# A change to a kernel

A Trainium2 kernel in Tile. Each change is traced through the code before it is run; then its result is given, and at the end why.

## The inputs

From the reference program:

~~~python
kernel_name = 'mk_gnn_resnorm_d2_gnn_r8_4030f5'
~~~

The reference program's inputs, by name, type and shape:

~~~text
x: float32 [12500, 32]
src: int32 [400000]
dst: int32 [400000]
edge_attr_16: float32 [400000, 16]
edge_attr_3: float32 [400000, 3]
L0_gnn_g1: float32 [32, 160]
L0_gnn_mu1: float32 [5, 3]
L0_gnn_sigma1: float32 [5, 3]
L0_gnn_root1: float32 [32, 32]
L0_gnn_b1: float32 [32]
L0_gnn_gam1: float32 [32]
L0_gnn_bet1: float32 [32]
L0_gnn_g2: float32 [32, 160]
L0_gnn_mu2: float32 [5, 3]
L0_gnn_sigma2: float32 [5, 3]
L0_gnn_root2: float32 [32, 32]
L0_gnn_b2: float32 [32]
L0_gnn_gam2: float32 [32]
L0_gnn_bet2: float32 [32]
L0_gnn_gs: float32 [32, 32]
L0_gnn_mus: float32 [1, 3]
L0_gnn_sigmas: float32 [1, 3]
L0_gnn_roots: float32 [32, 32]
L0_gnn_bs: float32 [32]
L0_gnn_gams: float32 [32]
L0_gnn_bets: float32 [32]
L1_gnn_Wf1: float32 [80, 64]
L1_gnn_bf1: float32 [64]
L1_gnn_Wf2: float32 [64, 64]
L1_gnn_bf2: float32 [64]
L1_gnn_Wn1: float32 [64, 64]
L1_gnn_bn1: float32 [64]
L1_gnn_Wn2: float32 [64, 32]
L1_gnn_bn2: float32 [32]
~~~

## The kernel

This version passes the check below. Parts that the changes do not touch are left out, as marked.

~~~python
from contextlib import ExitStack
import concourse.bass as bass
import concourse.tile as tile
from concourse import mybir
from concourse.bass import ds
from concourse.masks import make_identity
from concourse._compat import with_exitstack
F32 = mybir.dt.float32
F16 = mybir.dt.float16
F8 = mybir.dt.float8e4
I32 = mybir.dt.int32
AF = mybir.ActivationFunctionType
ALU = mybir.AluOpType
AX = mybir.AxisListType
ET = mybir.EngineType
PSUM = bass.MemoryType.PSUM
P = 128
NN = 12500
NE = 400000
NT = 98
NP = NT * P
NWIN = NP + P
NCOL = NE // P
NCH = 105
JC = 30
CB = [c * NCOL // NCH for c in range(NCH + 1)]
NG = 49
BB = [0, 1] + list(range(5, NCH + 1, 5))
NB = len(BB) - 1
BW = 5 * JC
MC = 7
NM = NCH // MC
SL = NG * P
PAY = 77
BIG = 1.0e6
LP = 690
OFF = 5
HL = 8
BT = 14
NBT = NT // BT
DONE = object()
def run(*gens):
    gens = [g for g in gens if g is not None]
    while gens:
        gens = [g for g in gens if next(g, DONE) is not DONE]
def batch_of(c):
    b = max(k for k in range(NB) if BB[k] <= c)
    return b, (c - BB[b]) * JC
def few(gen, n, after=0):
    for _ in range(after):
        yield
    for _ in range(n):
        if next(gen, DONE) is DONE:
            return
        yield
@with_exitstack
def gnn_kernel(ctx: ExitStack, tc: tile.TileContext, I, out, dbg=None):
    nc = tc.nc
    dbg = dbg or {}
    nch = dbg.get("nch", NCH)
    cp = ctx.enter_context(tc.tile_pool(name="cp", bufs=1))
    def ctile(shape, dt, name, pool=None):
        return (pool or cp).tile(shape, dt, tag=name, name=name)
    scr = [nc.dram_tensor(f"scr{c}", (SL, PAY), F32).ap() for c in range(NCH)]
    sld = [nc.dram_tensor(f"sld{c}", (SL,), F16).ap() for c in range(NCH)]
    bcd = [nc.dram_tensor(f"bcd{m}", (NG, MC, P), F16).ap() for m in range(NM)]
    hot = [nc.dram_tensor(f"hot{m}", (7, P, MC, 3, 7, P), F8).ap() for m in range(NM)]
    y1d = nc.dram_tensor("y1d", (NWIN, 65), F32).ap()
    y2d = nc.dram_tensor("y2d", (NWIN, 32), F32).ap()
    hdd = nc.dram_tensor("hdd", (NWIN, 64), F32).ap()
    hsd = nc.dram_tensor("hsd", (NWIN, 65), F32).ap()
    d1d = nc.dram_tensor("d1d", (P, NT, 65), F32).ap()
    s1d = nc.dram_tensor("s1d", (NWIN, 193), F32).ap()
    s2d = nc.dram_tensor("s2d", (NWIN, 160), F32).ap()
    hd1 = nc.dram_tensor("hd1", (NP, 32), F32).ap()
    r1d = nc.dram_tensor("r1d", (P, NT, 65), F32).ap()
    x1d = nc.dram_tensor("x1d", (NWIN, 64), F16).ap()
    ident = ctile([P, P], F32, "ident")
    make_identity(nc, ident)
    ident16 = ctile([P, P], F16, "ident16")
    nc.vector.tensor_copy(ident16, ident)
    tri = ctile([P, P], F16, "tri")
    nc.gpsimd.memset(tri, 1.0)
    nc.gpsimd.affine_select(out=tri, in_=tri, compare_op=ALU.is_gt, fill=0.0, base=0,
                            pattern=[[1, P]], channel_multiplier=-1)
    iota_h = ctile([P, 256], F16, "iota_h")
    nc.gpsimd.iota(iota_h, pattern=[[1, 256]], base=1, channel_multiplier=0, allow_small_or_imprecise_dtypes=True)
    iota_p = ctile([P, 2], F32, "iota_p")
    nc.gpsimd.iota(iota_p, pattern=[[P, 2]], base=1, channel_multiplier=1, allow_small_or_imprecise_dtypes=True)
    pm = ctile([P, 1], F32, "pm")
    nc.vector.tensor_single_scalar(pm, iota_p[:, 0:1], NN - (NT - 1) * P + 0.5, op=ALU.is_lt)
    ones_r = ctile([1, P], F32, "ones_r")
    ones_m = ctile([P, P], F32, "ones_m")
    zt = ctile([P, 7 * PAY], F32, "zt")
    mmax = ctile([P, JC], F32, "mmax")
# ... lines 96 to 112 left out
    def zero_table(d):
        run(zero_parts(d))
# ... lines 115 to 153 left out
    class Conv:
# ... lines 155 to 171 left out
        def rows(self, c):
# ... lines 173 to 183 left out
            yield from self.load_sb(c)
        def last_rows(self, c):
            self.load_blk(c)
            yield
            yield from self.rows(c)
# ... lines 189 to 332 left out
    def first_conv(qp, bp, wp, pp):
# ... lines 334 to 385 left out
        def roots():
# ... lines 387 to 390 left out
            for g in range(26):
                if g < 25:
                    nt = min(4, NT - 4 * g)
                    k = 32 * nt
                    tp = pp.tile([P, P], F32, tag="misc", name=f"rt{g}", bufs=2)
                    nc.tensor.transpose(tp[:k, :], xt[:, 4 * g:4 * g + nt, :].rearrange("p t f -> p (t f)"), ident)
                    tss[g] = wp.tile([P, P], F32, tag=("ny", "nz")[g % 2], name=f"rts{g}", bufs=1)
                    nc.scalar.copy(tss[g][:k, :], tp[:k, :])
                if g > 0:
                    o = 4 * g - 4
                    nt = min(4, NT - o)
                    k = 32 * nt
                    ts = tss.pop(g - 1)
                    po = pp.tile([P, 4, 64], F32, tag="misc", name=f"ro{g}", bufs=2)
                    nc.tensor.matmul(po[:, :nt, :], ts[:k, :], wbd[:k, :nt, :], start=True, stop=True)
                    rs = ros[g % 2]
                    nc.vector.tensor_add(rs[:, :nt, 0:64], po[:, :nt, :],
                                         brow[:, None, :].to_broadcast([P, nt, 64]))
                    nc.sync.dma_start(r1d[:, o:o + nt, :], rs[:, :nt, :])
                yield
        def batch(b):
# ... lines 412 to 447 left out
            def squares(k):
                r = []
                for d in range(3):
                    i = 3 * k + d
                    sq = wp.tile([P, BW], F32, tag="sq", name=f"sq{b}_{i}", bufs=5)[:, :w]
                    nc.scalar.activation(sq, e3[:, d, :], AF.Square, bias=nmu[:, i:i + 1])
                    r.append(sq)
# ... lines 455 to 553 left out
        with tc.manual_schedule(engines={ET.PE, ET.DVE, ET.Activation, ET.SP}):
# ... lines 555 to 563 left out
            next(first)
            load_e16(0)
            run(zero_scr(0), load_wc())
# ... lines 567 to 574 left out
            next(first)
            next(first)
            run(place(0), first)
            wg = rg = xg = zg = iter(())
            us = cv.units()
            early = {ready(b) + 3: b for b in range(NBT - 1) if ready(b) < nch}
            for i in range(-2, nch + 3):
# ... lines 582 to 589 left out
                if i == -1:
                    run(xg)
# ... lines 592 to 600 left out
                run(xg if i == -2 else None,
# ... lines 602 to 611 left out
                    few(first_block(wp, pp, 2, early[i]), 10, 1) if i in early else None,
# ... lines 613 to 616 left out
                if i == 0:
                    for b in range(NBT - 1):
                        if ready(b) < nch:
                            late(ready(b), BT * P * (b + 1))
                    c = (nch - 1) // MC * MC
                    if done_blocks(c):
                        late(c, done_blocks(c) * Update.BT * P)
                if i == nch - 1:
                    unfit(wp, pp)
            for b in range(len(early), NBT):
                run(first_block(wp, pp, 2, b))
# ... lines 628 to 636 left out
    def tiles(b):
        return slice(BT * b, BT * b + BT)
# ... lines 639 to 648 left out
    def ready(b):
        return -(-BT * P * (b + 1) * NCH // NN) + 1
    def done_blocks(c):
        return min(6, NN * c // NCH // (Update.BT * P))
    class Norm:
# ... lines 654 to 659 left out
        def sums(self, pp, z, tag, bufs, name):
            k = 448 // self.n
            t = pp.tile([P, k, self.n], F32, tag=tag, name=self.name + name, bufs=bufs)
            for o in range(0, BT, k):
                nc.tensor.matmul(t, ones_m, z[:, o:o + k, :], start=o == 0, stop=o + k == BT)
# ... lines 665 to 670 left out
        def block(self, wp, pp, tag, bufs, b, z, sq):
            if b == 0:
# ... lines 673 to 675 left out
                nc.vector.tensor_scalar_mul(self.piv, self.piv, 1.0 / (BT * P))
            nc.vector.tensor_sub(z, z, self.piv[:, None, :].to_broadcast([P, BT, self.n]))
            if b == NBT - 1:
                nc.vector.tensor_scalar_mul(z[:, BT - 1, :], z[:, BT - 1, :], pm)
            nc.scalar.activation(sq, z, AF.Square)
            yield
            ts = [self.sums(pp, v, tag, bufs, f"{b}_{q}") for q, v in enumerate((z, sq))]
# ... lines 683 to 696 left out
            nc.vector.tensor_sub(self.of, bet, t)
    def first_block(wp, pp, bufs, b):
        t = tiles(b)
        z = wp.tile([P, BT, 65], F32, tag="nz", name=f"nz{b}", bufs=1)
        nc.sync.dma_start(z, r1d[:, t, :])
        y = wp.tile([P, BT, 65], F32, tag="ny", name=f"ny{b}", bufs=1)
        nc.sync.dma_start(y, nodes(y1d)[:, t, :])
        yield
        yield
        nc.vector.tensor_copy(cnt[:, t], y[:, :, 64])
        nc.vector.tensor_scalar_max(rc[:, t], cnt[:, t], 1.0)
        nc.vector.reciprocal(rc[:, t], rc[:, t])
        nc.vector.tensor_mul(y[:, :, 0:64], y[:, :, 0:64], rc[:, t, None].to_broadcast([P, BT, 64]))
        nc.vector.tensor_add(z[:, :, 0:64], z[:, :, 0:64], y[:, :, 0:64])
        yield
        yield from nm1.block(wp, pp, "misc", bufs, b, z[:, :, 0:64], y[:, :, 0:64])
        nc.sync.dma_start(d1d[:, t, :], z)
        yield
    def second_block(wp, pp, bufs, b, r2):
        t = tiles(b)
        y = wp.tile([P, BT, 32], F32, tag="ny", name=f"nw{b}", bufs=1)
        nc.sync.dma_start(y, nodes(y2d)[:, t, :])
        yield
        yield
        nc.vector.tensor_mul(y, y, rc[:, t, None].to_broadcast([P, BT, 32]))
        nc.vector.tensor_add(r2[:, t, :], r2[:, t, :], y)
        yield
        yield from nm2.block(wp, pp, "misc", bufs, b, r2[:, t, :], y)
    def second_roots(wp, pp, bufs, r2):
        for g in range(25):
            nt = min(4, NT - 4 * g)
            k, t = 32 * nt, slice(4 * g, 4 * g + nt)
            tp = pp.tile([P, P], F32, tag="misc", name=f"la{g}", bufs=bufs)
            nc.tensor.transpose(tp[:k, :], r2[:, t, :].rearrange("p t f -> p (t f)"), ident)
            yield
            ts = wp.tile([P, P], F32, tag="lts", name=f"lb{g}")
            nc.scalar.copy(ts[:k, :], tp[:k, :])
            yield
            po = pp.tile([P, 4, 32], F32, tag="misc", name=f"lo{g}", bufs=bufs)
            nc.tensor.matmul(po[:, :nt, :], ts[:k, :], rw2[:k, :nt, :], start=True, stop=True)
            yield
            nc.scalar.copy(r2[:, t, :], po[:, :nt, :])
            nc.gpsimd.tensor_add(r2[:, t, :], r2[:, t, :], b2b[:, None, :].to_broadcast([P, nt, 32]))
            yield
    def elu(pool, t, res, tag, bufs, name):
        p = pool.tile([P, BT, 32], F32, tag=tag, name=name + "p", bufs=bufs)
        n = pool.tile([P, BT, 32], F32, tag=tag, name=name + "n", bufs=bufs)
        nc.scalar.activation(n, t, AF.Relu, scale=-1.0)
        nc.scalar.activation(n, n, AF.Exp, scale=-1.0)
        nc.scalar.activation(p, t, AF.Relu)
        nc.vector.scalar_tensor_tensor(res, n, -1.0, p, op0=ALU.add, op1=ALU.add)
    def layer_norm(pool, z, tag, bufs, name):
        nt = z.shape[1]
        sh = [P, nt, 32]
# ... lines 751 to 763 stand in the diff
            t = tiles(b)
            sh = [P, BT, 32]
            v = wp.tile(sh, F32, tag="nv", name=f"hv{b}")
            nc.vector.tensor_mul(v, hs[:, t, 0:32], nm1.sc[:, None, 0:32].to_broadcast(sh))
            nc.vector.tensor_add(v, v, nm1.of[:, None, 0:32].to_broadcast(sh))
            elu(wp, v, r2[:, t, :], "ne", 4, f"h{b}")
            nc.scalar.copy(htab[:, t, 0:32], r2[:, t, :])
            nc.gpsimd.tensor_sub(htab[:, t, 32:64], r2[:, t, :], htab[:, t, 0:32])
            nc.sync.dma_start(nodes(hd1)[:, t, :], r2[:, t, :])
            yield
    def shortcut():
        for b in range(NBT):
            t = tiles(b)
            sh = [P, BT, 32]
            nc.gpsimd.tensor_mul(hs[:, t, 32:64], hs[:, t, 32:64], nm1.sc[:, None, 32:64].to_broadcast(sh))
            yield
            nc.gpsimd.tensor_add(hs[:, t, 32:64], hs[:, t, 32:64], nm1.of[:, None, 32:64].to_broadcast(sh))
            yield
    def second_conv(wp, pp, htab):
        cv = Conv(wp, pp, htab, 5, 6, False, gt2, 80, 2, y2d, False, 1, 2)
        with tc.manual_schedule(engines={ET.PE, ET.DVE, ET.Activation, ET.SP, ET.Pool}):
            nc.sync.dma_start(hs[:, tiles(0), :], d1d[:, tiles(0), :])
            cv.load_hot(0)
            cv.load_blk(0)
            nc.sync.dma_start(hs[:, tiles(1), :], d1d[:, tiles(1), :])
            for g in range(1, HL):
                cv.load_hot(g)
            for b in range(2, NBT):
                nc.sync.dma_start(hs[:, tiles(b), :], d1d[:, tiles(b), :])
            if nch > 1:
                cv.load_blk(1)
            fn = first_norm(wp, htab)
            run(few(fn, 2))
            us, lp, sp = cv.units(), second_roots(wp, pp, 3, r2), shortcut()
            early = {ready(b) + 3: b for b in range(NBT - 1) if ready(b) < nch}
            for c in range(nch + 3):
                run(few(us, 7),
                    fn if c == 0 else None,
                    cv.tail(c - 2) if 0 <= c - 2 < nch else None,
                    few(lp, max(2, 100 // max(1, nch - 1) + 1), 5) if c > 0 else None,
                    few(sp, 14 // max(1, nch - 1) + 1, 5) if c > 0 else None,
                    few(second_block(wp, pp, 3, early[c], r2), 9, 1) if c in early else None)
                if c == 0:
                    nc.sync.dma_start(x1, nodes(I["x"]))
                if c + 2 < nch:
                    cv.load_blk(c + 2)
                if 0 <= c - 3 < nch:
                    cv.put(c - 3)
            run(lp, sp)
            for b in range(len(early), NBT):
                run(second_block(wp, pp, 3, b, r2))
            nm2.scale(wp, gam2, bet2)
    def second_norm(wp, pp):
        sh = [P, BT, 32]
        for b in range(NBT):
            t = tiles(b)
            nc.gpsimd.tensor_add(hs[:, t, 32:64], hs[:, t, 32:64], nm2.of[:, None, :].to_broadcast(sh))
            v = wp.tile(sh, F32, tag="es", name=f"xv{b}", bufs=3)
            nc.vector.tensor_mul(v, r2[:, t, :], nm2.sc[:, None, :].to_broadcast(sh))
# ... lines 823 to 829 stand in the diff
            if "x1" in dbg:
                nc.sync.dma_start(nodes(dbg["x1"])[:, t, :], x1[:, t, :])
            nc.gpsimd.tensor_add(x1[:, t, :], x1[:, t, :], bn2[:, None, :].to_broadcast(sh))
    def flow(wp, pp, mp2):
        nm = (nch + MC - 1) // MC
        NU = NG * nm
        blks, bcs, wins, hots, dhs, ess, xss, tvs, vals, pds, pss, psrs, hds, blts, sps = ({} for _ in range(15))
        his = [ctile([P, MC, 129], F16, f"hi{k}", wp) for k in range(3)]
        for h in his:
            nc.vector.memset(h[:, :, 128:129], 1.0)
        wf = wp.tile([P, 2, 2, 64], F32, tag="t", name="wf", bufs=3)
        for k in range(2):
            for q in range(4):
                for h in range(2):
                    r = 32 if ((q < 2) == (k == 0)) == (h == 0) else 0
                    nc.sync.dma_start(wf[32 * q:32 * q + 32, k, h, :], I["Wf1"][r:r + 32, :])
        wfs = ctile([P, 2, 2, P], F16, "wfs", wp)
        load_bn2()
        load_update_weights()
        wv = wf.rearrange("p k h f -> p k (h f)")
        nc.vector.tensor_copy(wfs[:, 0], wv)
        nc.vector.tensor_sub(wfs[:, 1], wv, wfs[:, 0])
        def load_blk(g):
            m, s = divmod(g, NG)
            n = 4 if s % 7 == 0 else 3
            t = wp.tile([P, MC, 4, PAY], F32, tag="blk", name=f"fb{g}", bufs=3)
            blts[g] = (t, n)
            for k in range(n):
                blks[g + k] = t[:, :, k, :]
            for i in range(MC):
                nc.sync.dma_start(t[:, i, 0:n], scr[m * MC + i].rearrange("(r s) w -> r s w", s=NG)[:, s:s + n, :])
                yield
        def load_hot(g):
            m, u = divmod(g // 7, 7)
            if g // 7 % 3 < 2:
                t = wp.tile([P, MC, 3, 7, P], F8, tag="hot", name=f"fh{g}")
            else:
                t = mp2.tile([P, MC, 3, 7, P], F8, tag="r2", name=f"fh{g}")
            for k in range(7):
                hots[g + k] = t[:, :, :, k, :]
            for i in range(MC):
                nc.sync.dma_start(t[:, i], hot[m][u][:, i])
                yield
        def load_bc(g):
            m, s = divmod(g, NG)
            bcs[g] = wp.tile([P, MC, P], F16, tag="bc", name=f"fc{g}", bufs=5)
            nc.sync.dma_start(bcs[g], bcd[m][s].rearrange("c r -> (c r)").partition_broadcast(P))
        def load_win(m, i):
            if i == 0:
                wins[m] = wp.tile([P, MC, 64], F16, tag="win", name=f"fw{m}")
            nc.sync.dma_start(wins[m][:, i, :], x1d[ds(base_reg(m * MC + i, ET.SP), P), :])
        def node_hots(g):
            dhs[g] = wp.tile([P, MC, P], F16, tag="dt", name=f"fd{g}", bufs=3)
            nc.vector.tensor_scalar(dhs[g], bcs.pop(g), iota_p[:, 0:1], None, op0=ALU.is_equal)
        def edge_hots(g):
# ... lines 885 to 927 left out
                    for l in range(2):
                        nc.tensor.matmul(v, xs[:, i, :], wfs[:, l, i // 4, :], start=(l == 0), stop=(l == 1))
                nc.vector.tensor_tensor(t[:, i0:i1], pr[:, :n], blk[:, i0:i1, None, 0:64].to_broadcast([P, n, 2, 64]),
                                        op=ALU.add)
            tv = t.rearrange("p c h f -> p c (h f)")
            nc.scalar.activation(tv, tv, AF.Relu)
            tvs[g] = tv
        def split(g):
            tv, hi = tvs.pop(g), his[g % 3]
            nc.scalar.copy(hi[:, 0:MC - 1, 0:128], tv[:, 0:MC - 1])
            yield
            nc.vector.tensor_copy(hi[:, MC - 1, 0:128], tv[:, MC - 1])
            lo = wp.tile([P, MC, P], F16, tag="lo", name=f"lo{g}", bufs=3)
            nc.gpsimd.tensor_sub(lo, tv, hi[:, :, 0:128])
            vals[g] = (hi, lo)
            yield
        def sums(g):
            m, s = divmod(g, NG)
            (hi, lo), es, ht = vals.pop(g), ess.pop(g), hots.pop(g)
            if s == 0:
                pds[m] = pp.tile([P, MC, 64], F32, tag="pd", name=f"pd{m}", bufs=1)
            pd = pds[m]
            psr = pss[g] = pp.tile([P, 2, 65], F32, tag="psr", name=f"psr{g}", bufs=2)
            for i in range(MC):
                nc.tensor.matmul(pd[:, i, :], ht[:, i, 2, :], hi[:, i, 0:64], start=(s == 0 and i == 0), stop=False,
                                 skip_group_check=True)
                nc.tensor.matmul(pd[:, i, :], ht[:, i, 2, :], lo[:, i, 0:64], start=False, stop=(s == NG - 1),
                                 skip_group_check=True)
                for h in range(2):
                    nc.tensor.matmul(psr[:, h, :], es[:, i, 128 * h:128 * h + 128], hi[:, i, 64:129],
                                     start=(i == 0 and h == 0), stop=False, skip_group_check=True)
                    nc.tensor.matmul(psr[:, h, 0:64], es[:, i, 128 * h:128 * h + 128], lo[:, i, 64:128],
                                     start=False, stop=(i == MC - 1), skip_group_check=True)
            blks.pop(g)
        def pack(g):
            m, s = divmod(g, NG)
            pk = wp.tile([P, 2, 65], F32, tag="pk", name=f"pk{g}")
            nc.scalar.copy(pk, pss.pop(g))
            psrs[g] = pk
            if s == NG - 1:
                hd = wp.tile([P, MC, 64], F32, tag="hd", name=f"hd{m}")
                nc.scalar.copy(hd, pds.pop(m))
                hds[m] = hd
        def keep(g):
            s = g % NG
            v = hs[:, 2 * s:2 * s + 2, :]
            if g < NG:
                nc.gpsimd.tensor_copy(v, psrs.pop(g))
            else:
                nc.gpsimd.tensor_add(v, v, psrs.pop(g))
        with tc.manual_schedule(engines={ET.PE, ET.DVE, ET.Activation, ET.SP, ET.Pool}):
            run(load_hot(0), load_blk(0), load_blk(4))
            update_weights(wp, pp)
            second_norm(wp, pp)
            for i in range(MC):
                load_win(0, i)
            up = Update(wp, pp)
            early = done_blocks((nm - 1) * MC)
            lh, lb = iter(()), [iter(()), iter(())]
            for g in range(-8, NU + 3):
                if g > -7:
                    k = g - g % 7 + 7
                    if g % 7 == 4 and k + 7 < NU:
                        lh = load_hot(k + 7)
                    if g % 7 == 1 and 0 < k < NU:
                        lb[0] = load_blk(k)
                    if g % 7 == 5 and 0 < k < NU:
                        lb[1] = load_blk(k + 4)
                    run(few(lb[0], 2), few(lb[1], 2), few(lh, 1))
                if g + 8 < NU:
                    load_bc(g + 8)
                if 0 <= g and 7 <= g % NG < 14 and g // NG + 1 < nm:
                    load_win(g // NG + 1, g % NG - 7)
                if 0 <= g + 1 < NU:
                    pre(g + 1)
                if 0 <= g - 2 < NU:
                    pack(g - 2)
                if 0 <= g + 3 < NU:
                    rows(g + 3)
                sp = split(g + 1) if 0 <= g + 1 < NU else iter(())
                next(sp, DONE)
                if 0 <= g < NU:
                    edge_hots(g)
                if 0 <= g + 4 < NU:
                    node_hots(g + 4)
                next(sp, DONE)
                if 0 <= g - 2 < NU:
                    keep(g - 2)
                if 0 <= g - 1 < NU:
                    sums(g - 1)
                m, s = divmod(g - 4, NG)
                if m > 0 and s % 3 == 0 and s < 3 * MC:
                    put_rows(hdd, (m - 1) * MC + s // 3, hds[m - 1][:, s // 3, :])
                if 0 <= g - NU + 12 < early:
                    up.load(g - NU + 12)
            steps = up.run()
            if early:
                next(steps)
            for i in range(MC):
                put_rows(hdd, (nm - 1) * MC + i, hds[nm - 1][:, i, :])
                if early:
                    next(steps)
            for k in range(early, Update.NBK):
                up.load(k)
            run(steps)
    def load_update_weights():
        nc.sync.dma_start(wfe[0:64, :], I["Wf2"])
        nc.sync.dma_start(wfe[64:65, :], I["bf2"].rearrange("(a f) -> a f", a=1))
        nc.sync.dma_start(wn1, I["Wn1"])
        nc.sync.dma_start(bn1, I["bn1"].rearrange("(f a) -> f a", a=1))
        nc.sync.dma_start(wn2, I["Wn2"])
    def load_bn2():
        nc.sync.dma_start(bn2, I["bn2"].partition_broadcast(P))
    def update_weights(wp, pp):
        tp = pp.tile([64, 65], F32, tag="psr", name="wt", bufs=2)
        nc.tensor.transpose(tp, wfe, ident[0:65, 0:65])
        ws = wp.tile([64, 65], F32, tag="pk", name="wfet")
        nc.scalar.copy(ws, tp)
        pw = pp.tile([65, 64], F32, tag="psr", name="ww", bufs=2)
        nc.tensor.matmul(pw, ws, wn1, start=True, stop=True)
        nc.scalar.copy(wu, pw)
        for w, v in ((wu16, wu), (w216, wn2)):
            nc.scalar.copy(w[:, 0], v)
            nc.gpsimd.tensor_sub(w[:, 1], v, w[:, 0])
    class Update:
        BT = 12
        NBK = -(-NT // BT)
        NG = -(-NT // 4)
        ENDS = (5, 11, 17, 21, 24)
        def __init__(self, wp, pp):
            self.wp, self.pp = wp, pp
            self.hbt, self.hbs, self.hps, self.xps, self.xss, self.f2s, self.his, self.los = ({} for _ in range(8))
        def load(self, k):
            o, n = k * self.BT, min(self.BT, NT - k * self.BT)
            j, r = k // 6, k % 6
            if j not in self.hbt:
                self.hbt[j] = self.wp.tile([P, 6 * self.BT, 64], F32, tag="hot", name=f"hb{j}")
            self.hbs[k] = self.hbt[j][:, r * self.BT:r * self.BT + n, :]
            nc.sync.dma_start(self.hbs[k], nodes(hdd)[:, o:o + n, :])
        def prepare(self, k):
            o = k * self.BT
            v = hs[:, o:min(o + self.BT, NT), :]
            n = v.shape[1]
            nc.gpsimd.tensor_add(v[:, :, 64], v[:, :, 64], cnt[:, o:o + n])
            nc.vector.tensor_add(v[:, :, 0:64], v[:, :, 0:64], self.hbs.pop(k))
            hp = [self.wp.tile([P, self.BT, 65], F16, tag="bc", name=f"hp{k}_{l}", bufs=5) for l in range(2)]
            nc.scalar.copy(hp[0][:, 0:n], v)
            nc.gpsimd.tensor_sub(hp[1][:, 0:n], v, hp[0][:, 0:n])
            self.hps[k] = hp
        def size(self, g):
            return min(4, NT - 4 * g)
        def flip(self, g):
            nt = self.size(g)
            k, o = divmod(4 * g, self.BT)
            xp = self.pp.tile([65, 2, 4, P], F16, tag="xp", name=f"uxp{g}", bufs=3)
            for l in range(2):
                for t in range(nt):
                    nc.tensor.transpose(xp[:, l, t, :], self.hps[k][l][:, o + t, :], ident16)
            self.xps[g] = xp
        def keep(self, g):
            nt = self.size(g)
            xp = self.xps.pop(g)
            xs = self.wp.tile([65, 2, 4, P], F16, tag="es", name=f"uxs{g}", bufs=3)
            nc.scalar.copy(xs[:, 0, :nt], xp[:, 0, :nt])
            nc.vector.tensor_copy(xs[:, 1, :nt], xp[:, 1, :nt])
            self.xss[g] = xs
        def layer1(self, g):
            nt = self.size(g)
            xs = self.xss.pop(g)
            f1 = self.pp.tile([64, 4, P], F32, tag="pr", name=f"uf1{g}", bufs=2)
            for l in range(2):
                for w in range(2):
                    nc.tensor.matmul(f1[:, :nt], wu16[:, w], xs[:, l, :nt], start=(l + w == 0), stop=(l + w == 2))
            f2 = self.wp.tile([64, 4, P], F32, tag="t", name=f"uf2{g}", bufs=3)
            hi = self.wp.tile([64, 4, P], F16, tag="xs", name=f"uhi{g}", bufs=3)
            lo = self.wp.tile([64, 4, P], F16, tag="lo", name=f"ulo{g}", bufs=3)
            nc.scalar.activation(hi[:, :nt], f1[:, :nt], AF.Relu, bias=bn1)
            nc.scalar.activation(f2[:, :nt], f1[:, :nt], AF.Relu, bias=bn1)
            nc.gpsimd.tensor_sub(lo[:, :nt], f2[:, :nt], hi[:, :nt])
            self.his[g] = (hi, lo)
        def layer2(self, g):
            nt = self.size(g)
            po = self.pp.tile([P, 4, 32], F32, tag="psr", name=f"upo{g}", bufs=2)
            parts = self.his.pop(g)
            for t in range(nt):
                for l in range(2):
                    for w in range(2):
                        nc.tensor.matmul(po[:, t, :], parts[l][:, t, :], w216[:, w], start=(l + w == 0),
                                         stop=(l + w == 2))
            v = x1[:, 4 * g:4 * g + nt, :]
# ... lines 1118 to 1145 stand in the diff
        t = pp.tile([1, P], F32, tag="misc", name="uft", bufs=2)
        nc.tensor.transpose(t, m, ident)
        w = wp.tile([1, 1], F32, tag="ufw", name="ufw")
        nc.vector.tensor_reduce(w, t, axis=AX.X, op=ALU.max)
        nc.vector.tensor_single_scalar(flag, w, float(P), op=ALU.is_gt)
    def if_unfit():
        v = nc.values_load(flag[0:1, 0:1], min_val=0, max_val=1,
                           skip_runtime_bounds_check_because="the flag is a comparison's result")
        return tc.If(v > 0)
    class Any:
        def __init__(self, wp, pp):
            self.wp, self.pp = wp, pp
            self.low = ctile([P, P], F32, "low", wp)
            nc.gpsimd.memset(self.low, 1.0)
            nc.gpsimd.affine_select(out=self.low, in_=self.low, compare_op=ALU.is_gt, fill=0.0, base=0,
                                    pattern=[[-1, P]], channel_multiplier=1)
        def load(self, c):
            self.n = {}
            for k in ("src", "dst"):
                i = self.wp.tile([P, JC], I32, tag="gi" + k, name="gi" + k)
                nc.sync.dma_start(i, I[k].rearrange("p (c j) -> p c j", j=JC)[:, ds(c, 1), :]
                                  .rearrange("p a j -> p (a j)"))
                f = self.wp.tile([P, JC], F32, tag="gf" + k, name="gf" + k)
                nc.vector.tensor_copy(f, i)
                x = self.wp.tile([P, JC], F32, tag="gx" + k, name="gx" + k)
                nc.vector.tensor_scalar(x, f, 0.0, BIG, op0=ALU.is_lt, op1=ALU.mult)
                nc.vector.tensor_add(x, x, f)
                nc.vector.tensor_copy(i, x)
                self.n[k] = (f, x, i)
            self.valid = self.wp.tile([P, JC], F32, tag="gv", name="gv")
            nc.vector.tensor_single_scalar(self.valid, self.n["dst"][0], 0.0, op=ALU.is_ge)
        def rows(self, table, k, j, w, dt, tag):
            t = self.wp.tile([P, w], dt, tag=tag, name=tag)
            nc.vector.memset(t, 0.0)
            nc.gpsimd.indirect_dma_start(
                out=t, out_offset=None, in_=table,
                in_offset=bass.IndirectOffsetOnAxis(ap=self.n[k][2][:, j:j + 1], axis=0),
                bounds_check=NN - 1, oob_is_err=False)
            return t
        def weights(self, c, j, k0, nk):
            e3 = self.wp.tile([P, 3], F32, tag="ge", name="ge")
            nc.sync.dma_start(e3, I["ea3"].rearrange("p d (c j) -> p c d j", j=JC)[:, ds(c, 1), :, j]
                              .rearrange("p a d -> p (a d)"))
            d = self.wp.tile([P, nk, 3], F32, tag="gd", name="gd")
            r = slice(3 * k0, 3 * k0 + 3 * nk)
            nc.vector.tensor_add(d, e3[:, None, :].to_broadcast([P, nk, 3]),
                                 nmu[:, r].rearrange("p (k d) -> p k d", d=3))
            nc.vector.tensor_mul(d, d, d)
            nc.vector.tensor_mul(d, d, wsc[:, r].rearrange("p (k d) -> p k d", d=3))
            w = self.wp.tile([P, nk], F32, tag="gw", name="gw")
            nc.vector.tensor_reduce(w, d, axis=AX.X, op=ALU.add)
            nc.scalar.activation(w, w, AF.Exp)
            nc.vector.tensor_scalar_mul(w, w, self.valid[:, j:j + 1])
            return w
# ... lines 1200 to 1261 left out
        with tc.tile_pool(name="g2", bufs=1) as wp, tc.tile_pool(name="gp2", bufs=1, space=PSUM) as pp:
            any_ = Any(wp, pp)
            wce = ctile([16, 2, 64], F32, "wce", wp)
            wxe = ctile([64, 2, 64], F32, "wxe", wp)
            bce = ctile([1, 2, 64], F32, "bce", wp)
            for h in range(2):
                nc.sync.dma_start(wce[:, h, :], I["Wf1"][64:80, :])
                nc.sync.dma_start(wxe[32 * (1 - h):32 * (1 - h) + 32, h, :], I["Wf1"][0:32, :])
                nc.sync.dma_start(wxe[32 * h:32 * h + 32, h, :], I["Wf1"][32:64, :])
                nc.sync.dma_start(bce[:, h, :], I["bf1"].rearrange("(a f) -> a f", a=1))
            zero_table(hdd)
            zero_table(hsd)
            with tc.For_i(0, nch, 1) as c:
                any_.load(c)
                for j in range(JC):
                    x = wp.tile([P, 64], F32, tag="gx2", name="gx2")
                    for k, e in enumerate(("src", "dst")):
                        r = any_.rows(x1d, e, j, 64, F16, "gr" + e)
                        nc.vector.tensor_add(x[:, 32 * k:32 * k + 32], r[:, 0:32], r[:, 32:64])
                    xp = pp.tile([64, P], F32, tag="gxp", name="gxp")
                    nc.tensor.transpose(xp, x, ident)
                    xs = wp.tile([64, P], F32, tag="gxs", name="gxs")
                    nc.vector.tensor_copy(xs, xp)
                    e = wp.tile([16, P], F32, tag="ge16", name="ge16")
                    nc.sync.dma_start(e, I["ea16"][ds(c, 1), j // 6, 16 * (j % 6):16 * (j % 6) + 16, :]
                                      .rearrange("a k p -> (a k) p"))
                    pc = pp.tile([P, 2, 64], F32, tag="gpc", name="gpc")
                    nc.tensor.matmul(pc, e, wce, start=True, stop=False)
                    nc.tensor.matmul(pc, xs, wxe, start=False, stop=False)
                    nc.tensor.matmul(pc, ones_r, bce, start=False, stop=True)
                    v = wp.tile([P, 2, 65], F32, tag="gvv", name="gvv")
                    nc.vector.tensor_scalar_max(v[:, :, 0:64], pc, 0.0)
                    nc.vector.memset(v[:, :, 64:65], 1.0)
                    nc.vector.tensor_scalar_mul(v, v, any_.valid[:, j:j + 1])
                    any_.add(hdd, "dst", j, v[:, 0, 0:64], 64)
                    any_.add(hsd, "src", j, v[:, 1, :], 65)
            nc.sync.dma_start(hs, nodes(hsd))
    def any_update():
        with tc.tile_pool(name="g5", bufs=2) as wp, tc.tile_pool(name="gp5", bufs=1, space=PSUM) as pp:
            load_update_weights()
            update_weights(wp, pp)
            nc.vector.tensor_add(hs[:, :, 64], hs[:, :, 64], cnt)
            for t in range(NT):
                hb = wp.tile([P, 64], F32, tag="hb", name="ghb")
                nc.sync.dma_start(hb, hdd[t * P:t * P + P, :])
                nc.vector.tensor_add(hs[:, t, 0:64], hs[:, t, 0:64], hb)
                xp = pp.tile([65, P], F32, tag="xp", name="ghp")
                nc.tensor.transpose(xp, hs[:, t, :], ident)
                xs = wp.tile([65, P], F32, tag="xs", name="ghx")
                nc.vector.tensor_copy(xs, xp)
                f1 = pp.tile([64, P], F32, tag="f1", name="gf1")
                nc.tensor.matmul(f1, wu, xs, start=True, stop=True)
                f2 = wp.tile([64, P], F32, tag="f2", name="gf2")
                nc.scalar.activation(f2, f1, AF.Relu, bias=bn1)
                po = pp.tile([P, 32], F32, tag="po", name="gpo")
# ... lines 1317 to 1323 stand in the diff
        hs = ctile([P, NT, 65], F32, "hs", pool)
        xtab1 = ctile([P, NT, 64], F16, "xtab1", pool)
        wfe = ctile([65, 64], F32, "wfe", pool)
        wn1 = ctile([64, 64], F32, "wn1", pool)
        bn1 = ctile([64, 1], F32, "bn1", pool)
        wn2 = ctile([64, 32], F32, "wn2", pool)
        bn2 = ctile([P, 32], F32, "bn2", pool)
        wu = ctile([65, 64], F32, "wu", pool)
        wu16 = ctile([65, 2, 64], F16, "wu16", pool)
        w216 = ctile([64, 2, 32], F16, "w216", pool)
    x1 = hs = xtab1 = wfe = wn1 = bn1 = wn2 = bn2 = wu = wu16 = w216 = None
    cnt = ctile([P, NT], F32, "cnt")
    rc = ctile([P, NT], F32, "rc")
    nm1, nm2 = Norm(64, "n1"), Norm(32, "n2")
    flag = ctile([1, 1], I32, "flag")
    gt1 = ctile([96, 2, 64], F32, "gt1")
    gt2 = ctile([80, 2, 32], F32, "gt2")
    with tc.tile_pool(name="q1", bufs=1) as qp, tc.tile_pool(name="b1", bufs=2) as bp, \
            tc.tile_pool(name="w1", bufs=2) as wp, tc.tile_pool(name="ps1", bufs=1, space=PSUM) as pp:
        first_conv(qp, bp, wp, pp)
    with tc.tile_pool(name="mid", bufs=1) as mp:
        mid_tiles(mp)
        with tc.tile_pool(name="mid2", bufs=1) as mp2:
            r2 = ctile([P, NT, 32], F32, "r2", mp2)
            with tc.tile_pool(name="ht", bufs=1) as htp:
                htab = ctile([P, NT, 64], F16, "htab", htp)
                with tc.tile_pool(name="w2", bufs=2) as wp, tc.tile_pool(name="ps2", bufs=1, space=PSUM) as pp:
                    dump_table("y1", y1d)
                    second_conv(wp, pp, htab)
                    dump_table("h", hd1)
            dump_table("y2", y2d)
            with tc.tile_pool(name="w3", bufs=2) as wp, tc.tile_pool(name="ps3", bufs=1, space=PSUM) as pp:
                flow(wp, pp, mp2)
    with if_unfit():
        any_conv(I["x"], 6, 0, True, s1d, y1d, gt1, 96)
        dump_table("y1", y1d)
        with tc.tile_pool(name="midg", bufs=1) as mp:
            mid_tiles(mp)
            with tc.tile_pool(name="midg2", bufs=1) as mp2:
                r2 = ctile([P, NT, 32], F32, "r2", mp2)
                with tc.tile_pool(name="g3", bufs=2) as wp, tc.tile_pool(name="gp3", bufs=1, space=PSUM) as pp:
                    for b in range(NBT):
                        run(first_block(wp, pp, 2, b))
                    nm1.scale(wp, gam1, bet1)
                    nc.sync.dma_start(hs, d1d)
                    run(first_norm(wp, xtab1), shortcut())
                    dump_table("h", hd1)
                any_conv(hd1, 5, 6, False, s2d, y2d, gt2, 80)
                dump_table("y2", y2d)
                with tc.tile_pool(name="g4", bufs=2) as wp, tc.tile_pool(name="gp4", bufs=1, space=PSUM) as pp:
                    run(second_roots(wp, pp, 3, r2))
                    for b in range(NBT):
                        run(second_block(wp, pp, 3, b, r2))
                    nm2.scale(wp, gam2, bet2)
                    nc.sync.dma_start(x1, nodes(I["x"]))
# ... lines 1379 to 1404 left out
def kernel(**inputs):
    import numpy as np
    import concourse.bacc as bacc
    from concourse.bass_utils import run_bass_kernel_spmd
# ... lines 1409 to 1419 left out
~~~

## The check

Each version is built for the chip and then run in the instruction-level simulator with its race detector on. The run must end, and the outputs must be finite and agree with the reference within bounds. A version can fail by a data race, a semaphore race, a deadlock, NaN or inf, wrong values, a read of memory that it has not written, or a refusal by the build. The simulator fills memory that was never written with NaN and refuses most reads of bytes that still belong to an earlier tile. Tile gives a tile its slot at its first write; tiles of one tag take their slots in the order in which the code first writes them, while other ready work may be reordered; a deadlock over slots is found when the kernel is built.

## Change 1, to the kernel above

~~~diff
--- before.py
+++ after.py
@@ -751,13 +751,17 @@
         mean = pool.tile([P, nt], F32, tag="lmean", name=name + "m")
         nc.vector.tensor_reduce(mean, z, axis=AX.X, op=ALU.add)
         nc.vector.tensor_scalar_mul(mean, mean, 1.0 / 32)
+        yield
         nc.vector.tensor_sub(z, z, mean[:, :, None].to_broadcast(sh))
         sq = pool.tile(sh, F32, tag=tag, name=name + "q", bufs=bufs)
         nc.scalar.activation(sq, z, AF.Square)
+        yield
         var = pool.tile([P, nt], F32, tag="lvar", name=name + "v")
         nc.vector.tensor_reduce(var, sq, axis=AX.X, op=ALU.add)
         nc.vector.tensor_scalar(var, var, 1.0 / 32, 1e-5, op0=ALU.mult, op1=ALU.add)
+        yield
         r = rsqrt(pool, var, name)
+        yield
         nc.vector.tensor_mul(z, z, r[:, :, None].to_broadcast(sh))
     def first_norm(wp, htab):
         for b in range(NBT):
@@ -823,7 +827,7 @@
             nc.vector.tensor_add(v, v, hs[:, t, 32:64])
             elu(wp, v, r2[:, t, :], "t", 3, f"x{b}")
             nc.vector.tensor_add(x1[:, t, :], x1[:, t, :], r2[:, t, :])
-            layer_norm(wp, x1[:, t, :], "t", 3, f"ln1_{b}")
+            run(layer_norm(wp, x1[:, t, :], "t", 3, f"ln1_{b}"))
             nc.scalar.copy(xtab1[:, t, 0:32], x1[:, t, :])
             nc.gpsimd.tensor_sub(xtab1[:, t, 32:64], x1[:, t, :], xtab1[:, t, 0:32])
             nc.sync.dma_start(nodes(x1d)[:, t, :], xtab1[:, t, :])
@@ -1118,28 +1122,32 @@
             nc.vector.tensor_add(v, v, po[:, :nt, :])
             if g in self.ENDS:
                 i = self.ENDS.index(g)
-                finish(self.wp, 4 * self.ENDS[i - 1] + 4 if i else 0, 4 * g + nt, "t", 3)
+                self.fin = finish(self.wp, 4 * self.ENDS[i - 1] + 4 if i else 0, 4 * g + nt, "t", 3)
         def run(self):
             self.prepare(0)
-            for g in range(self.NG + 3):
-                if g % 3 == 1 and g // 3 + 1 < self.NBK:
+            self.fin = iter(())
+            for g in range(self.NG + 4):
+                if g % 3 == 0 and g // 3 + 1 < self.NBK:
                     self.prepare(g // 3 + 1)
                 if g < self.NG:
                     self.flip(g)
                 if 0 <= g - 1 < self.NG:
-                    self.layer1(g - 1)
-                if g < self.NG:
-                    self.keep(g)
-                if 0 <= g - 3 < self.NG:
-                    self.layer2(g - 3)
+                    self.keep(g - 1)
+                if 0 <= g - 2 < self.NG:
+                    self.layer1(g - 2)
+                if 0 <= g - 4 < self.NG:
+                    self.layer2(g - 4)
+                next(self.fin, DONE)
                 yield
+            run(self.fin)
             dump("hs", hs)
     def finish(wp, a, e, tag, bufs):
-        layer_norm(wp, x1[:, a:e, :], tag, bufs, f"ln2_{a}")
+        yield from layer_norm(wp, x1[:, a:e, :], tag, bufs, f"ln2_{a}")
         f = min(e, NT - 1)
         nc.sync.dma_start(out[a * P:f * P, :].rearrange("(t p) f -> p t f", p=P), x1[:, a:f, :])
         if e == NT:
             nc.sync.dma_start(out[f * P:NN, :], x1[0:NN - f * P, f, :])
+        yield
     def unfit(wp, pp):
         m = wp.tile([P, 1], F32, tag="late", name="ufm")
         nc.vector.tensor_reduce(m, mmax, axis=AX.X, op=ALU.max)
@@ -1317,7 +1325,7 @@
                 nc.tensor.matmul(po, f2, wn2, start=True, stop=True)
                 nc.vector.tensor_add(x1[:, t, :], x1[:, t, :], po)
             for a in range(0, NT, BT):
-                finish(wp, a, a + BT, "sq", 2)
+                run(finish(wp, a, a + BT, "sq", 2))
     def mid_tiles(pool):
         nonlocal x1, hs, xtab1, wfe, wn1, bn1, wn2, bn2, wu, wu16, w216
         x1 = ctile([P, NT, 32], F32, "x1", pool)
~~~

### Trace

1. The diff, hunk by hunk.
 - `layer_norm`: becomes a generator with four `yield`s. Tiles `lmean`, the square (caller's tag), `lvar` and the one that `rsqrt` returns now live across yields.
 - `second_norm`: `run(layer_norm(...))`, tag "t", 3 buffers.
 - `Update.layer2`: stores `self.fin = finish(...)` in place of calling it.
 - `Update.run`: `self.fin` starts empty. `prepare` moves from `g % 3 == 1` to `g % 3 == 0`. `keep`, `layer1` and `layer2` shift to g-1, g-2 and g-4. The loop has NG + 4 trips, with one `next(self.fin, DONE)` per trip and `run(self.fin)` after the loop. Touches PSUM tags "xp", "pr", "psr" and SBUF tags "bc", "es", "t", "xs", "lo".
 - `finish`: `yield from layer_norm`, the output DMAs, one `yield`.
 - `any_update`: `run(finish(...))`, tag "sq", 2 buffers.

2. `second_norm` and `any_update`. Is a generator left undriven there? `run(*gens)` loops until every `next` returns DONE, so both execute the whole body in order. Inside a method, `run(self.fin)` names the module function, because class scope is not searched from a method body. In `second_norm` the statements come out in the old order. These two places close.

3. `prepare` moved one trip earlier. NT = 98 and BT = 12 give NBK = 9; NG = 25. Trip 0 now does `prepare(1)`, trip 3 `prepare(2)`, trip 21 `prepare(8)`; trip 24 tests 9 < 9 and skips. Is `self.hbs[k]` loaded in time? `early = done_blocks(98)` = min(6, 11666 // 1536 = 7) = 6, so blocks 0 to 5 are loaded inside the main loop. The first `next(steps)` is trip 0, which needs blocks 0 and 1, and the seven in the `put_rows` loop are trips 1 to 7, which need blocks 2 and 3. Blocks 6 to 8 are loaded before `run(steps)`, and `prepare(6)` falls at trip 15. `hs` is complete because `keep(NU - 1)` is issued at g = NU + 1, inside the loop. This closes.

4. Tag "bc", 5 buffers, two `hp` tiles per block. After trip 0, four are held. At trip 3 `prepare(2)` takes the fifth slot and then the slot of `hp0_0`, whose readers are the flips of trips 0 to 2, all earlier in the code on PE. The wait points backwards, so no cycle. Each flip g reads block g // 3: flip 3 reads block 1, made at trip 0; flip 24 reads block 8, made at trip 21. This closes.

5. "xp", 3 buffers. `flip(g)` then `keep(g - 1)`: two tiles live at most. One is 2 * 4 * 128 * 2 = 2048 bytes, exactly a bank as the Trainium skill's PSUM page sizes it. "es", 3 buffers: `keep(g - 1)` writes while `layer1(g - 2)` still has to read the previous one, so two live.
 Trip 2: flip(2), keep(1), layer1(0) on the `xs` written at trip 1. Trip 24: flip(24), keep(23), layer1(22), layer2(20). Trip 25: keep(24); trip 26: layer1(24); trip 28: layer2(24). range(29) ends at 28, so every group passes through.

6. "xs" and "lo", 3 buffers. At trip g, `layer1(g - 2)` allocates before `layer2(g - 4)` reads, so groups g-4, g-3 and g-2 are live: three. The new slot belongs to group g-5, read by `layer2(g - 5)` one trip earlier. This closes.
 "t", 3 buffers: does the norm's square, held across one yield, block an `f2`? Inside the loop it is written at the end of one trip and read by the `tensor_reduce` at the end of the next, with at most one `f2` written between. Two slots remain for `f2`, whose reader follows inside the same `layer1`. No cycle.

7. How many `next` calls does one `finish` need? The first computes `mean` and stops at the first `yield`. The second does the subtraction and the Square. The third computes `var`. The fourth runs `r = rsqrt(pool, var, name)` and stops. Only the fifth issues `nc.vector.tensor_mul(z, z, r...)` and then `nc.sync.dma_start(out[a * P:f * P, :]...)`, stopping at the last `yield`. So five are needed for the rows to reach `out`.

8. Does each generator get five? `ENDS = (5, 11, 17, 21, 24)`, and `layer2(g - 4)` runs group G at trip G + 4, ahead of `next(self.fin, DONE)` in the same trip.
 - Group 5: created at trip 9, stepped at 9, 10, 11, 12, 13. Five; the next creation is at 15. Complete.
 - Group 11: created at 15, stepped 15 to 19. Complete before 21.
 - Group 17: created at 21, stepped at 21, 22, 23, 24. At trip 25 `layer2(21)` executes `self.fin = finish(...)` before the `next`. Four steps only.
 - Group 21: created at 25, stepped at 25, 26, 27. At trip 28 `layer2(24)` replaces it. Three steps only.
 - Group 24: created at 28, stepped once, then drained by `run(self.fin)`.

9. Is anything else holding the replaced generators? `self.fin` is their only name, and no `run(self.fin)` stands in `layer2`. The `run(self.fin)` after the loop sees only the last object. The dropped generator is closed at its suspended yield, which issues no instruction.

10. What is lost. Group 17 covers a = 4 * 11 + 4 = 48 to e = 72: the final multiply and the DMA to `out[6144:9216]` are never emitted. Group 21 covers a = 72, e = 88: its `rsqrt`, multiply and DMA to `out[9216:11264]` are never emitted. Together 5120 of 12500 output rows have no write. Could another printed line write them? The other caller of `finish` is `any_update`, on the fallback path for inputs that do not fit; the printed fitting path has only `Update`. The last group starts at a = 88, so it does not cover them.

11. How does it show? No tile read is left without a writer: `var` and `r` of the dropped norms merely lose their readers, and x1 of those tiles is not read again. Nothing waits on the missing instructions, so no hang follows. The unwritten rows of `out` keep their initial fill, which the check states is NaN. Had the output been prefilled with finite values, the same rows would be wrong values instead.

12. Weighing. The pipeline shift, slots and banks hold up. The replaced generators are certain on every schedule, since the loss happens while the instructions are being generated. The forecast is that the run ends with NaN in output rows 6144 to 11263; finite wrong values are the less likely form of the same fault.

Verdict before the run: it produces NaN or inf (chance of passing: 2 in 100).

### Result

The version produced NaN or inf.

~~~text
output 0 (12500, 32): relative error nan (under 2e-2 is asked for); farthest at (6144, 0): nan for 1.692667841911316; 163840 of 400000 elements are not finite
~~~

## Trying a fix

Steps 7 to 10 already found this fault. The message's farthest element (6144, 0) is the first row of group 17's range, and 163840 non-finite elements are 5120 rows of 32, rows 6144 to 11263. A repair can drain the old `self.fin` before `layer2` rebinds it.

~~~diff
--- before.py
+++ after.py
@@ -1123,4 +1123,5 @@
             if g in self.ENDS:
                 i = self.ENDS.index(g)
+                run(self.fin)
                 self.fin = finish(self.wp, 4 * self.ENDS[i - 1] + 4 if i else 0, 4 * g + nt, "t", 3)
         def run(self):
~~~

Trip 25 now issues group 17's multiply and output DMA, and trip 28 issues group 21's `rsqrt`, multiply and DMA, before each name is rebound. For groups 5, 11 and 17 the drain finds an empty or finished iterator. The old norm's tiles are read before the new norm writes its own, so slot waits point backwards. The remaining risk is a second fault in the shifted pipeline that the NaN rows hid, which seems small because only those rows were not finite. Chance of passing: 95 in 100.

The patched version passed the check.

The run confirms that draining at the rebinding lets every output row be written and agree within bounds, and that the shifted pipeline builds and runs; the patched version was not run on a chip. The patch cures the fault. It gives up little of the spreading: group 17's fifth step falls into trip 25, where it would also fall at one step per trip, and group 21's fourth and fifth steps are issued together in trip 28. The other printed callers of `layer_norm` and `finish` drive them to the end, through `run` or `yield from`.

## Why change 1 failed

Rule, from the code: a generator's remaining statements are emitted only if something steps it, and rebinding the one name that holds it discards them. The `out` DMA of `finish` is issued in the fifth step. Before the change `layer2` called `finish` as a plain function, so every norm was emitted whole.

A chip would be harmed too: on the fitting path the failing program has no instruction writing those rows, so they would keep whatever the buffer held.

The trace in hindsight. Steps 7 and 8 decided it, by counting five needed steps against four and three; the row range of step 10 and the NaN fill of step 11 hold too.

Step 4, "whose readers are the flips of trips 0 to 2, all earlier in the code on PE", is false: `nc.gpsimd.tensor_sub(hp[1][:, 0:n], v, hp[0][:, 0:n])` also reads that tile on Pool. It too is earlier in the code, so the conclusion stands. Step 8, "stepped at 9, 10, 11, 12, 13. Five", leaves out trip 14, and for group 11 trip 20: each gets six steps, the sixth of which ends the generator. Step 11, "`var` and `r` of the dropped norms merely lose their readers", is false: group 17's `var` is read by `rsqrt`, and group 21, stopped after three steps, never makes `r`.

To carry over. When a call becomes a generator stepped once per loop trip and held in one variable, count the steps it needs against the trips until that variable is reassigned, for every interval and not just the first, or drain the old generator before the reassignment.
